# A change to a kernel

A Trainium2 kernel in raw Bass. Each change is traced through the code before it is run; then its result is given, and at the end why.

## The inputs

From the reference program:

~~~python
kernel_name = 'mk_adaln_d1_jaxref_r4_376f7b'
~~~

The reference program's inputs, by name, type and shape:

~~~text
L0_attn_x: float32 [1, 2048, 512]
L0_attn_Q_w: float32 [16, 512, 128]
L0_attn_Q_b: float32 [16, 128]
L0_attn_K_w: float32 [16, 512, 128]
L0_attn_K_b: float32 [16, 128]
L0_attn_V_w: float32 [16, 512, 128]
L0_attn_V_b: float32 [16, 128]
L0_attn_O_w: float32 [16, 128, 512]
L0_attn_O_b: float32 [512]
L0_ffn_Wr: float32 [512, 64]
L0_ffn_router_bias: float32 [64]
L0_ffn_Wg: float32 [64, 512, 128]
L0_ffn_Wu: float32 [64, 512, 128]
L0_ffn_Wd: float32 [64, 128, 512]
L0_ffn_Sg: float32 [2, 512, 512]
L0_ffn_Su: float32 [2, 512, 512]
L0_ffn_Sd: float32 [2, 512, 512]
L0_c: float32 [1, 512]
L0_wmod: float32 [512, 3072]
~~~

## The kernel

This version passes the check below. Parts that the changes do not touch are left out, as marked.

~~~python
from contextlib import ExitStack
import numpy as np
import concourse.bass as bass
from concourse import mybir
F32 = mybir.dt.float32
F32R = mybir.dt.float32r
BF16 = mybir.dt.bfloat16
F16 = mybir.dt.float16
I32 = mybir.dt.int32
U32 = mybir.dt.uint32
ALU = mybir.AluOpType
ACT = mybir.ActivationFunctionType
# ... lines 13 to 22 left out
def adaln_block(nc, x, Q_w, Q_b, K_w, K_b, V_w, V_b, O_w, O_b, Wr, router_bias, Wg, Wu, Wd, Sg, Su, Sd,
                c_in, wmod, out):
    _, S, D = x.shape
    H, _, DH = Q_w.shape
    E, _, HE = Wg.shape
    NS, _, HS = Sg.shape
    TOPK = 4
# ... lines 30 to 42 left out
    with ExitStack() as ctx:
        def sem(name):
            return ctx.enter_context(nc.semaphore(name))
# ... lines 46 to 94 left out
        kT_lo = a.place("kT_lo", [P, S], F32R)
        qT_hi = a.place("qT_hi", [P, 512], F32R)
        qT_lo = a.place("qT_lo", [P, 512], F32R)
        v16_at = a.at
        v16 = a.place("v16", [P, QB, 2, TB, P], F16)
        vT16 = a.place("vT16", [P, 2, 512], F16)
        at_f = a.place("at_f", [P, 512], F32)
        wv_abs = a.place("wv_abs", [P, DC, P], BF16)
        exps_at = a.at
        exps = a.place("exps", [P, TB, S], F32)
        halves_at = a.at
        p_hi16 = a.place("p_hi16", [P, QB, TB, 512], F16)
        p_lo16 = a.place("p_lo16", [P, QB, TB, 512], F16)
        pT_at = a.at
        pT = a.place("pT", [P, PTS, 2, TB, TB, P], F16)
        spare_at = a.at
        assert a.at <= nc.sbuf_usable_end, a.at
        pre = SbufMap(nc, exps_at)
        n1 = pre.place("n1", [P, 2, TB, D], F32)
        h_tmp = pre.place("h_tmp", [P, DC, 512], F32)
        assert pre.at <= halves_at, pre.at
        pre = SbufMap(nc, halves_at)
        wmod_sb = pre.place("wmod_sb", [P, DC, 3 * D], F32)
        sc_bc = pre.place("sc_bc", [P, DC, P], F32)
        mod_tmp = pre.place("mod_tmp", [P, 2, D], F32)
        bias_rows = pre.place("bias_rows", [3 * H, P], F32)
        assert pre.at <= pT_at, pre.at
        x_sb = SbufMap(nc, pT_at).place("x_sb", [P, NT, D], F32)
        HH = TB
        AUS, AFS = 4, 2
        WOS = len(raw)
        assert H == QB * DC and D == 512
        def wo_part(part, hd):
            return (hT_hi, hT_lo)[part][:, hd % DC, D * (hd // DC):D * (hd // DC) + D]
        def wo_raw(hd):
            return raw[hd % WOS][:].rearrange("p c d -> p (c d)")
        EARLY = 6
        a_early = SbufMap(nc, w_at).place("a_early", [P, EARLY, HH, P], F32)
        gob = SbufMap(nc, kqv_at - D * 4).place("gob", [P, D], F32)
        o = SbufMap(nc, kqv_at)
        a_hi, a_lo = [], []
        for i in range(AUS):
            a_hi.append(o.place(f"a_hi{i}", [P, HH, P], F32R))
            a_lo.append(o.place(f"a_lo{i}", [P, HH, P], F32R))
        a_f = o.place("a_f", [P, AFS, HH, P], F32)
        assert o.at <= v16_at, o.at
        acc = SbufMap(nc, pT_at).place("acc", [P, NT, D], F32)
        assert spare_at - pT_at >= NT * D * 4
        h2T_hi = SbufMap(nc, halves_at).place("h2T_hi", [P, DC, S], F32R)
        h2T_lo = SbufMap(nc, exps_at).place("h2T_lo", [P, DC, S], F32R)
        assert exps_at + DC * S * 4 <= halves_at
        assert halves_at + DC * S * 4 <= pT_at
        EX = 4
        GATHS = 4
        f = SbufMap(nc, w_at)
        n2 = f.place("n2", [P, 1, TB, D], F32)
        o_tmp = f.place("o_tmp", [P, D], F32)
        h2_tmp = f.place("h2_tmp", [P, 512], F32)
        s_raw = [SbufMap(nc, kqv_at - 3 * D * 4).place("s_raw0", [P, 3, D], F32)]
        assert f.at <= kqv_at - 3 * D * 4
        s_hi, s_lo = [None] * 3, [None] * 3
        f = SbufMap(nc, kqv_at)
        s_hi[1] = f.place("s_hi1", [P, 3, D], F32R)
        s_lo[1] = f.place("s_lo1", [P, 3, D], F32R)
        xbT = f.place("xbT", [P, 2, D], F32)
        sil_s = f.place("sil_s", [P, 2, 512], F32)
        assert f.at <= v16_at
        f = SbufMap(nc, v16_at)
        s_hi[0] = f.place("s_hi0", [P, 3, D], F32R)
        s_lo[0] = f.place("s_lo0", [P, 3, D], F32R)
        wr_sb = f.place("wr_sb", [P, DC, E], F32)
        assert f.at <= exps_at
        f = SbufMap(nc, hT_at)
        hs_hi = f.place("hs_hi", [P, 2, 512], F32R)
        hs_lo = f.place("hs_lo", [P, 2, 512], F32R)
        wr_hi = f.place("wr_hi", [P, DC, E], F32R)
        wr_lo = f.place("wr_lo", [P, DC, E], F32R)
        logitsT_at = f.at
        logitsT = f.place("logitsT", [E, 2, 512], F32)
        tok_hot = SbufMap(nc, logitsT_at).place("tok_hot", [P, TOPK, NT // 2, E], F16)
        yb_at = f.at
        yb = f.place("yb", [P, EX, D], F32)
        slot_hot = SbufMap(nc, yb_at).place("slot_hot", [P, TOPK, NT // 2, CAP], F16)
        rb_bc = f.place("rb_bc", [P, E], F32)
        w_top = f.place("w_top", [P, NT, TOPK], F32)
        slot_u = f.place("slot_u", [P, NT, TOPK], U32)
        tok_i = f.place("tok_i", [P, NT], I32)
        tok_f = f.place("tok_f", [P, NT], F32)
        table = f.place("table", [P, E], I32)
        tri_bf = f.place("tri_bf", [P, P], BF16)
        ones_bf = f.place("ones_bf", [P, P], BF16)
        tok_now = f.place("tok_now", [P, EX], I32)
        sil_e = f.place("sil_e", [P, 2, P], F32)
        hE = f.place("hE", [P, 2, P], F32)
        routed_experts_at = f.at
        wg_sb = f.place("wg_sb", [P, EX, DC, HE], F32)
        wu_sb = f.place("wu_sb", [P, EX, DC, HE], F32)
        wd_sb = f.place("wd_sb", [P, EX, D], F32)
        experts_end = f.at
        s_hi[2] = f.place("s_hi2", [P, 3, D], F32R)
        s_lo[2] = f.place("s_lo2", [P, 3, D], F32R)
        assert f.at <= w_at, (f.at, w_at)
        xb_at = f.at
        xb = f.place("xb", [P, EX, D], F32)
        s_raw.append(f.place("s_raw1", [P, 3, D], F32))
        assert f.at <= kqv_at - 3 * D * 4
        r = SbufMap(nc, routed_experts_at)
        scores = r.place("scores", [P, NT, E], F32)
        onehot = [r.place(f"onehot{k}", [P, NT, E], BF16) for k in range(TOPK)]
# ... lines 204 to 209 left out
        idx_f = r.place("idx_f", [P, NT, TOPK], F32)
        pos_k = r.place("pos_k", [P, NT, TOPK], F32)
        valid = r.place("valid", [P, NT, TOPK], F32)
        r_tmp = [r.place(f"r_tmp{n}", [P, NT, TOPK], F32) for n in range(2)]
# ... lines 214 to 216 left out
        gath = [SbufMap(nc, at).place(f"gath{i}", [P, TOPK, D], F32) for i, at in enumerate(
            (yb_at, xb_at, routed_experts_at, routed_experts_at + TOPK * D * 4))]
        assert EX >= TOPK and 3 * EX >= 2 * TOPK and len(gath) == GATHS
        c_landed = sem("c_landed")
        mod_landed = [sem(f"mod_landed_{n}") for n in ("sa_ca", "ga", "sb_cb", "gb")]
        x_landed = [sem(f"x_landed{b}") for b in range(QB)]
        rows_landed, ob_landed = sem("rows_landed"), sem("ob_landed")
        raw_landed = [sem(f"raw_landed_{n}") for n in "qkv"]
        consts = sem("consts")
        c_step = sem("c_step")
        c_act = sem("c_act")
        mod_mm, mod_out = sem("mod_mm"), sem("mod_out")
        dve_step = sem("dve_step")
        pool_step = sem("pool_step")
        pool_waited, sp_waited, dve_waited = sem("pool_waited"), sem("sp_waited"), sem("dve_waited")
        tile_stat = sem("tile_stat")
        ln_stats, ln_rstd, ln_norm = sem("ln_stats"), sem("ln_rstd"), sem("ln_norm")
        ln_turned, ln_mod, ln_split = sem("ln_turned"), sem("ln_mod"), sem("ln_split")
        exps_clear = sem("exps_clear")
        w_hi, w_split, bias_ready = sem("w_hi"), sem("w_split"), sem("bias_ready")
        abs_ready, v_bound, at_scaled = sem("abs_ready"), sem("v_bound"), sem("at_scaled")
        v_scaled_half, v_scaled, abs_half = sem("v_scaled_half"), sem("v_scaled"), sem("abs_half")
        gen_done, gen_hi, gen_out = sem("gen_done"), sem("gen_hi"), sem("gen_out")
        strip_done, strip_out = sem("strip_done"), sem("strip_out")
        row_logits, row_probs = sem("row_logits"), sem("row_probs")
        rsum_scaled, rinv_ready = sem("rsum_scaled"), sem("rinv_ready")
        p_hi, p_lo = sem("p_hi"), sem("p_lo")
        p_turned = [sem(f"p_turned{i}") for i in range(PTS)]
        v_turned, pv_group = sem("v_turned"), sem("pv_group")
        at_ready, at_stored = sem("at_ready"), sem("at_stored")
        wo_landed = [sem(f"wo_landed{i}") for i in range(WOS)]
        wo_hi_ready, wo_split = sem("wo_hi_ready"), sem("wo_split")
        gob_ready, xo_landed, resid = sem("gob_ready"), [sem(f"xo_landed{b}") for b in range(QB)], sem("resid")
        a_landed = [sem(f"a_landed{i}") for i in range(AFS)]
        a_early_landed = [sem(f"a_early_landed{i}") for i in range(EARLY)]
        a_hi_ready, a_split, a_used = sem("a_hi_ready"), sem("a_split"), sem("a_used")
        o_out, o_summed = sem("o_out"), sem("o_summed")
        sw_landed = [sem(f"sw_landed{i}") for i in range(2)]
        wr_landed, rb_landed = sem("wr_landed"), sem("rb_landed")
        wr_hi_ready, wr_split = sem("wr_hi_ready"), sem("wr_split")
        sw_scaled, sw_hi, sw_split = sem("sw_scaled"), sem("sw_hi"), sem("sw_split")
        n2_stored = sem("n2_stored")
        logitsT_mm, logitsT_out = sem("logitsT_mm"), sem("logitsT_out")
        logits_mm, r_shift, r_exp, picked_ready, pos_mm, routed = (
            sem("logits_mm"), sem("r_shift"), sem("r_exp"), sem("picked_ready"), sem("pos_mm"), sem("routed"))
        experts_known, tok_hot_ready, slot_hot_ready, table_mm, table_ready = (
            sem("experts_known"), sem("tok_hot_ready"), sem("slot_hot_ready"), sem("table_mm"), sem("table_ready"))
        gate_done, silu_done, up_done = sem("gate_done"), sem("silu_done"), sem("up_done")
        hs_whole, hs_hi_ready, hs_split = sem("hs_whole"), sem("hs_hi_ready"), sem("hs_split")
        down_done, down_out, chunk_done = sem("down_done"), sem("down_out"), sem("chunk_done")
        e_landed = [sem(f"e_landed{i}") for i in range(EX)]
        xb_landed = [sem(f"xb_landed{i}") for i in range(EX)]
        tok_ready = sem("tok_ready")
        xb_turned, xbT_ready = sem("xb_turned"), sem("xbT_ready")
        e_gu, e_silu, e_h = sem("e_gu"), sem("e_silu"), sem("e_h")
        e_down, yb_ready = sem("e_down"), sem("yb_ready")
        yb_stored = [sem(f"yb_stored{i}") for i in range(EX)]
        g_landed = [sem(f"g_landed{i}") for i in range(GATHS)]
        gath_free, combined = sem("gath_free"), sem("combined")
        out_stored = sem("out_stored")
        order = [(kind, j) for j in range(QB) for kind in "qkv"]
        NG = len(order)
        G = {u: n for n, u in enumerate(order)}
        GROUPS = QB * (QB + 1) // 2
        SLOT_USES = [len(range(i, GROUPS, PTS)) for i in range(PTS)]
        def nth(kind, j, h):
            return h * NG + (G[kind, j] + 1)
        def bank_of(kind, j):
            return gen[G[kind, j] % GENS]
        def units(j):
            return TB * (j + 1)
        def strips_before(j):
            return sum(units(i) for i in range(j))
        def groups_before(j):
            return j * (j + 1) // 2
        def slot_of(j, g):
            return (groups_before(j) + g) % PTS
        def slot_turned(j, g, h):
            n = groups_before(j) + g
            return h * (4 * 16 * SLOT_USES[n % PTS]) + 4 * 16 * (n // PTS + 1)
        def slot_free(n, h):
            before = n + GROUPS - PTS if n >= PTS else n + (GROUPS - 1 - n) // PTS * PTS
            return h * GROUPS + (before + 1)
        def summed(j, g, h):
            return h * GROUPS + (GROUPS + groups_before(j) + g + 1)
        NSTRIP = strips_before(QB)
        assert NG % GENS == 0 and NSTRIP % STRIPS == 0
        def score_units(j):
            return [(t, ch, 512 if ch < j else (t + 1) * P) for t in range(TB) for ch in range(j + 1)]
        def stages(h, last):
            todo = [(h, 1, (h, 0), (h, 2)), (h, 2, (h, 1), (h, 3))]
            if last:
                return todo + [(h, 3, (h, 2), None)]
            return todo + [(h, 3, (h, 2), (h + 1, 0)), (h + 1, 0, (h, 3), (h + 1, 1))]
        UNITS = NT * H // HH
        TU = H // HH
        def a_rows(u):
            return a_early[:, u] if u < EARLY else a_f[:, u % AFS]
        def ln2_bank(b, ch):
            return strip[ch] if b < QB - 1 else gen[ch % 2]
        CB = 3
        MOE_CHUNKS = (3, 4)
        AFTER0 = MOE_CHUNKS[-1] + 1
        BEFORE = [(c, b) for b in range(QB) for c in range(CB)]
        AFTER = [(c, b) for b in range(QB) for c in range(AFTER0, SC)]
        EU = E // (len(MOE_CHUNKS) * QB)
        UNIT_MOE = len(BEFORE)
        UNIT_AFTER = UNIT_MOE + len(MOE_CHUNKS) * QB
        OUT_MOE, OUT_AFTER = NT, NT + len(MOE_CHUNKS) * NT
        def raw_of(c):
            return (0, c) if c <= 2 else (c % 2, c // 2 + 1 if c % 2 == 0 else c // 2 - 1)
# ... lines 328 to 331 left out
        SUMS = [strip[2], pv, gen[0], gen[1]]
        GATE_UP_AFTER = GATE_UP + [(strip[0], strip[1])]
        e_turn, e_gateup, e_out = gen[0], strip[0:2], strip[2]
        r_logitsT = (strip[0], strip[1], strip[1], strip[1])
        assert EU % EX == 0 and EU >= 2 * TB
        ROUTING = {1: [("scores", 0)], 2: [("best", 0), ("scores", 1)], 3: [("experts", 0)],
                   4: [("pick", 0), ("best", 1)], 5: [("experts", 1)], 6: [("pick", 1), ("place", 0)],
                   7: [("place2", 0), ("rows", 0)], 8: [("place", 1)], 9: [("place2", 1), ("rows", 1)],
                   10: [("table", 1)]}
        PLACES = {5: 0, 7: 1}
        TABLES = {8: 0, 10: 1}
        block = ctx.enter_context(nc.Block())
        @block.sync
        def _(sp):
            def wait_alone(semaphore, value):
                sp.wait_ge(semaphore, value)
                sp.sem_inc(sp_waited, 1)
            sp.dma_start(c_col[:], c_in.rearrange("o (c p) -> p (o c)", p=P),
                         allow_slow_non_contiguous=True).then_inc(c_landed, 16)
            wm = wmod.rearrange("(c p) n -> p c n", p=P)
            xt = x.rearrange("o (t p) d -> p (o t) d", p=P)
            w_dram = [w.rearrange("h (c p) d -> h p c d", p=P) for w in (Q_w, K_w, V_w)]
            def load_x(b):
                sp.dma_start(x_sb[:, TB * b:TB * b + TB, :], xt[:, TB * b:TB * b + TB, :]).then_inc(x_landed[b], 16)
            for n, bias in enumerate((Q_b, K_b, V_b)):
                sp.dma_start(bias_rows[H * n:H * n + H, :], bias).then_inc(rows_landed, 16)
            sp.dma_start(wmod_sb[:, :, 0:2 * D], wm[:, :, 0:2 * D]).then_inc(mod_landed[0], 16)
            load_x(0)
            load_x(1)
            for n in range(3):
                sp.dma_start(raw[n][:], w_dram[n][0]).then_inc(raw_landed[n], 16)
            load_x(2)
            load_x(3)
            sp.dma_start(wmod_sb[:, :, 2 * D:3 * D], wm[:, :, 2 * D:3 * D]).then_inc(mod_landed[1], 16)
            sp.wait_ge(mod_mm, 3)
            sp.dma_start(wmod_sb[:, :, 0:2 * D], wm[:, :, 3 * D:5 * D]).then_inc(mod_landed[2], 16)
            sp.wait_ge(mod_mm, 4)
            sp.dma_start(wmod_sb[:, :, 2 * D:3 * D], wm[:, :, 5 * D:6 * D]).then_inc(mod_landed[3], 16)
            def load_weights(h):
                for n in range(3):
                    sp.wait_ge(w_split, h * 3 + (n + 1))
                    sp.dma_start(raw[n][:], w_dram[n][bass.ds(h + 1, 1)].rearrange("o p c d -> (o p) c d")
                                 ).then_inc(raw_landed[n], 16)
            def turn_pair(h, j, r, g, part):
                rows = (p_hi16, p_lo16)[part][:, g, 2 * r:2 * r + 2, :].rearrange("p t c -> p (t c)")
                out = pT[:, slot_of(j, g), part, 2 * r:2 * r + 2].rearrange("p t k q -> p (t k) q")
                sp.dma_start_transpose(out, rows).then_inc(p_turned[slot_of(j, g)], 16)
            def turn_first_rows(h, j):
                wait_alone(p_hi, h * NT + (TB * j + 2))
# ... lines 381 to 386 stand in the diff
            def turn_last_rows(h, j):
                wait_alone(p_hi, h * NT + (TB * j + 4))
                for g in range(j + 1):
                    if g == QB - 1:
                        turn_pair(h, j, 0, g, 1)
                    turn_pair(h, j, 1, g, 0)
                    if g == 0:
                        wait_alone(p_lo, h * NT + (TB * j + 4))
                    turn_pair(h, j, 1, g, 1)
            def turn_values(h, j, ready):
                wait_alone(gen_out, nth("v", j, ready) + GENS)
                if j == 0 and not (isinstance(h, int) and h == 0):
                    wait_alone(pv_group, h * GROUPS + (groups_before(QB - 1) + 1))
                sp.dma_start_transpose(v16[:, j].rearrange("p n t d -> p (n t) d"), vT16[:].rearrange("p n c -> p (n c)")
                                       ).then_inc(v_turned, 16)
            def store_at(h, j):
                wait_alone(at_ready, h * QB + (j + 2))
                sp.dma_start(at_dram[bass.ds(h, 1), :, 512 * j:512 * j + 512].rearrange("o p s -> (o p) s"), at_f[:]
                             ).then_inc(at_stored, 16)
            def stage(h, j, prev, nxt):
                if j == 0:
# ... lines 408 to 420 stand in the diff
                if hd < WOS:
                    sp.wait_ge(w_split, 3 * H)
# ... lines 423 to 434 stand in the diff
                load_wo(hd)
            turn_first_rows(H - 1, 2)
            for hd in range(9, 12):
                load_wo(hd)
            turn_last_rows(H - 1, 2)
            store_at(H - 1, 1)
            turn_values(H - 1, 3, H - 1)
            load_wo(12)
            at_parts = at_dram.rearrange("(n h) p s -> n p h s", h=HH)
            def load_a(u):
                i, part = u // TU, u % TU
                src = at_parts[part][:, :, P * i:P * i + P]
                if u < EARLY:
                    sp.dma_start(a_early[:, u], src).then_inc(a_early_landed[u], 16)
                    return
                if u >= EARLY + AFS:
                    sp.wait_ge(a_split, u - AFS + 1)
                sp.dma_start(a_f[:, u % AFS], src).then_inc(a_landed[u % AFS], 16)
            def load_xo(b):
                sp.dma_start(acc[:, TB * b:TB * b + TB, :], xt[:, TB * b:TB * b + TB, :]).then_inc(xo_landed[b], 16)
            n2v = n2_dram.rearrange("(b t p) d -> b p t d", p=P, t=TB)
            def store_n2(b):
                sp.wait_ge(ln_norm, NT + TB * b + TB)
                sp.dma_start(n2v[b], n2[:, 0]).then_inc(n2_stored, 16)
            def load_chunk(c, parts=(GATE, UP, DOWN)):
                if c in (1, 2):
                    sp.wait_ge(sw_split, c)
                if c >= 4:
                    sp.wait_ge(sw_split, c - 1)
                s, cols = c // (SC // NS), slice(c % (SC // NS) * P, c % (SC // NS) * P + P)
                buf = raw_of(c)[0]
                for part in parts:
                    if part == DOWN:
                        sp.dma_start(s_raw[buf][:, DOWN, :], Sd[s][cols, :]).then_inc(sw_landed[buf], 16)
                    else:
                        sp.dma_start(s_raw[buf][:, part, :].rearrange("p (c h) -> p c h", c=DC),
                                     (Sg, Su)[part][s].rearrange("(c p) h -> p c h", p=P)[:, :, cols]
                                     ).then_inc(sw_landed[buf], 16)
            h, j = H - 1, QB - 1
            sp.wait_ge(gen_done, nth("v", j, h))
            sp.wait_ge(at_stored, 16 * (QB * h + 2))
            for u in range(EARLY):
                load_a(u)
            for hd in range(13, H):
                load_wo(hd)
            turn_first_rows(h, j)
            sp.wait_ge(strip_done, NSTRIP * H)
            for u in range(EARLY, EARLY + AFS):
                load_a(u)
            turn_last_rows(h, j)
# ... lines 485 to 549 left out
        def _(pool):
# ... lines 551 to 611 left out
                split_lo(0, h + 1)
                split_lo(1, h + 1)
                value_weight_sizes(h + 1)
                split_lo(2, h + 1)
                take_bias(h + 1)
            for hd in range(H):
                pool.wait_ge(gen_done, nth("v", hd // DC, H - 1))
                pool.wait_ge(wo_landed[hd % WOS], 16 * (hd // WOS + 1))
                nc.gpsimd.tensor_copy(wo_part(0, hd), wo_raw(hd)).then_inc(wo_hi_ready, 1)
                pool.wait_ge(wo_hi_ready, hd + 1)
                nc.gpsimd.tensor_tensor(wo_part(1, hd), wo_raw(hd), wo_part(0, hd).bitcast(F32), ALU.subtract
                                        ).then_inc(wo_split, 1)
            pool.wait_ge(ob_landed, 16)
            nc.gpsimd.tensor_tensor(gob[:], ga_bc[:], gob[:], ALU.mult).then_inc(gob_ready, 1)
            pool.wait_ge(gob_ready, 1)
            for i in range(NT):
                pool.wait_ge(xo_landed[i // TB], 16)
                nc.gpsimd.tensor_tensor(acc[:, i, :], acc[:, i, :], gob[:], ALU.add).then_inc(resid, 1)
            for b in range(QB):
                ln_scales(NT, b)
            pool.wait_ge(a_used, UNITS)
            link(nc.gpsimd.memset(tri_bf[:], 0.0))
            nc.gpsimd.affine_select(out=tri_bf[:], in_=tri_bf[:], compare_op=ALU.is_ge, fill=1.0, base=0,
                                    pattern=[[-1, P]], channel_multiplier=1).then_inc(consts, 1)
            nc.gpsimd.memset(ones_bf[:], 1.0).then_inc(consts, 1)
            nc.gpsimd.iota(iota_i[:], [[1, CAP]], base=0, channel_multiplier=0).then_inc(consts, 1)
            link(nc.gpsimd.iota(tok_i[:], [[P, NT]], base=0, channel_multiplier=1))
            link(nc.gpsimd.tensor_copy(tok_f[:], tok_i[:]))
            half = NT // 2
            for s in range(2):
                tiles = slice(half * s, half * s + half)
                pool.wait_ge(experts_known, s + 1)
                if s == 1:
                    pool.wait_ge(table_mm, TOPK)
                for k in range(TOPK):
                    nc.gpsimd.tensor_tensor(tok_hot[:, k], onehot[k][:, tiles],
                                            tok_f[:, tiles].unsqueeze(2).to_broadcast([P, half, E]), ALU.mult
                                            ).then_inc(tok_hot_ready, 1)
            pool.wait_ge(table_ready, 1)
            pool.wait_ge(n2_stored, 16 * QB)
            with pool.Fori(0, E // EX) as g:
                for i in range(EX):
                    wait_alone(xb_turned, g * EX + (i + 1))
                    nc.gpsimd.tensor_copy(tok_now[:, i:i + 1], table[:, bass.ds(g * EX + i, 1)]).then_inc(tok_ready, 1)
                    wait_alone(tok_ready, g * EX + (i + 1))
                    nc.gpsimd.indirect_dma_start(
                        out=xb[:, i, :], out_offset=None, in_=n2_dram,
                        in_offset=bass.IndirectOffsetOnAxis(ap=tok_now[:, i:i + 1], axis=0)).then_inc(xb_landed[i], 16)
            for i in range(EX):
                pool.wait_ge(yb_stored[i], 16 * (E // EX + 1))
# ... lines 662 to 669 stand in the diff
                    ).then_inc(g_landed[t % GATHS], 16)
        @block.scalar
        def _(act):
            act.wait_ge(c_landed, 16)
            nc.scalar.activation(c_exp[:], c_col[:], ACT.Exp, scale=-1.0).then_inc(c_act, 1)
            def ln_modulate(b):
                for ch in range(DC):
                    act.wait_ge(ln_turned, DC * b + ch + 1)
                    if b >= 1:
                        act.wait_ge(ln_split, DC * (b - 1) + ch + 1)
                    nc.scalar.activation(hT_hi[:, ch, 512 * b:512 * b + 512], strip[ch][:], ACT.Identity,
                                         bias=modT[:, ch:ch + 1], scale=scale_a[:, ch:ch + 1])
                    nc.scalar.activation(h_tmp[:, ch, :], strip[ch][:], ACT.Identity,
                                         bias=modT[:, ch:ch + 1], scale=scale_a[:, ch:ch + 1]).then_inc(ln_mod, 1)
            def split_hi(n):
                nc.scalar.activation(w_hi_t[n][:], raw[n][:], ACT.Copy).then_inc(w_hi, 1)
            def gen_hi_of(kind, j, h):
                act.wait_ge(gen_done, nth(kind, j, h))
                src = bank_of(kind, j)
                if kind == "q":
                    act.wait_ge(bias_ready, h + 1)
                    ins = nc.scalar.activation(qT_hi[:], src[:], ACT.Identity, bias=bias_now[:, 0:1])
                elif kind == "k":
                    ins = nc.scalar.activation(kT_hi[:, 512 * j:512 * j + 512], src[:], ACT.Identity,
                                               bias=bias_now[:, 1:2])
                else:
                    act.wait_ge(v_scaled, h + 1)
                    if not (isinstance(h, int) and h == 0 and j == 0):
                        act.wait_ge(v_turned, h * (16 * QB) + 16 * j)
                    ins = nc.scalar.activation(vT16[:, 0, :], src[:], ACT.Copy, scale=v_scale[:, 0:1])
                ins.then_inc(gen_hi, 1)
            def exp_row(h, j, t):
                act.wait_ge(row_logits, h * NT + (TB * j + t + 1))
                row = exps[:, t, 0:(TB * j + t + 1) * P]
                nc.scalar.activation(row, row, ACT.Exp, bias=nbias[:, t:t + 1],
                                     accum_out=rsum[:, t:t + 1]).then_inc(row_probs, 1)
            def probs_hi(h, j, prev, t):
                if t == 0 and prev is not None:
                    for g in range(min(j, prev[1]) + 1):
                        act.wait_ge(p_turned[slot_of(prev[1], g)], slot_turned(prev[1], g, prev[0]))
                act.wait_ge(rinv_ready, h * NT + (TB * j + t + 1))
                row = exps[:, t, 0:512 * (j + 1)].rearrange("p (g c) -> p g c", c=512)
                nc.scalar.activation(p_hi16[:, 0:j + 1, t, :], row, ACT.Copy, scale=rinv[:, t:t + 1]).then_inc(p_hi, 1)
            def attended(h, j):
                act.wait_ge(pv_group, summed(j, j, h))
                act.wait_ge(at_stored, h * (16 * QB) + 16 * (j + 1))
                act.wait_ge(at_scaled, h * 2 + 2)
                nc.scalar.activation(at_f[:], pv[:], ACT.Identity, bias=at_bias[:, 0:1], scale=at_scale[:, 0:1]
                                     ).then_inc(at_ready, 1)
            def take_at_scale(h):
                act.wait_ge(v_scaled, h + 1)
                act.wait_ge(bias_ready, h + 1)
                act.wait_ge(at_ready, h * QB + 1)
                nc.scalar.activation(at_scale[:], v_most[:], ACT.Copy, scale=1.0 / PSCALE).then_inc(at_scaled, 1)
                nc.scalar.activation(at_bias[:], bias_now[:, 2:3], ACT.Copy).then_inc(at_scaled, 1)
            def stage(h, j, prev, nxt):
                if nxt is not None and nxt[1] == 0:
# ... lines 727 to 734 left out
                if j == 0:
                    exp_row(h, j, 2)
                    exp_row(h, j, 3)
                    gen_hi_of("q", nxt[1], nxt[0])
                    gen_hi_of("k", nxt[1], nxt[0])
# ... lines 740 to 748 left out
                if prev is not None:
                    attended(*prev)
                if j == 0:
                    take_at_scale(h)
                    gen_hi_of("v", nxt[1], nxt[0])
                elif nxt is not None:
                    for kind in "qkv":
                        gen_hi_of(kind, nxt[1], nxt[0])
# ... lines 757 to 770 left out
            with act.Fori(0, H - 1) as h:
                for hh, j, prev, nxt in stages(h, False):
                    stage(hh, j, prev, nxt)
            for hh, j, prev, nxt in stages(H - 1, True)[0:2]:
                stage(hh, j, prev, nxt)
# ... lines 776 to 893 left out
        def _(dve):
# ... lines 895 to 935 left out
            def gen_out_of(kind, j, h):
# ... lines 937 to 941 left out
                elif kind == "k":
# ... lines 943 to 989 left out
            def stage(h, j, nxt):
# ... lines 991 to 998 left out
                if j == 0:
                    row_inverse(h, j, 2)
                    row_inverse(h, j, 3)
                    gen_out_of("q", nxt[1], nxt[0])
                    gen_out_of("k", nxt[1], nxt[0])
# ... lines 1004 to 1012 left out
                if nxt is not None:
                    hn, jn = nxt
# ... lines 1015 to 1069 left out
            with dve.Fori(0, H - 1) as h:
                for hh, j, prev, nxt in stages(h, False):
                    stage(hh, j, nxt)
            for hh, j, prev, nxt in stages(H - 1, True)[0:2]:
                stage(hh, j, nxt)
# ... lines 1075 to 1134 left out
            for i in range(NT):
# ... lines 1136 to 1141 left out
                elif i + 1 < NT:
# ... lines 1143 to 1172 left out
            def shared_units(first, outs, pairs, gate_up, chunks, beside):
                ends = max(c for c, b in pairs)
                for step, (c, b) in enumerate(pairs + [(None, None)]):
                    done = pairs[step - 1][1] if step >= 1 and pairs[step - 1][0] == ends else None
                    n = first + step
                    for part in range(2):
                        if done is not None:
                            for t in range(2 * part, 2 * part + 2):
                                shared_out(outs + done * TB + t, done * TB + t, SUMS[t])
                        if part == 0 and c is not None:
                            shared_mult(n, n % 2, gate_up[n % len(gate_up)][1])
                    if c is not None:
# ... lines 1185 to 1216 left out
            def route_experts(s):
# ... lines 1218 to 1225 left out
                link(nc.vector.tensor_copy(idx_f[:, m], idx[:, m, 0:TOPK]))
                for k in range(TOPK):
# ... lines 1228 to 1230 left out
            def route_pick(s):
# ... lines 1232 to 1235 left out
                link(nc.vector.tensor_reduce(total[:, m], vals[:, m, 0:TOPK], AX_X, ALU.add))
                link(nc.vector.reciprocal(inv4[:, m], total[:, m]))
                link(nc.vector.tensor_tensor(w_top[:, m], vals[:, m, 0:TOPK],
                                             inv4[:, m].unsqueeze(2).to_broadcast([P, half, TOPK]), ALU.mult))
            def route_place(s, picks=(0, 1)):
# ... lines 1241 to 1244 left out
                for k in picks:
                    link(nc.vector.tensor_tensor(prod[:, m], onehot[k][:, m], pos[:], ALU.mult))
                    link(nc.vector.tensor_reduce(pos_k[:, m, k], prod[:, m], AX_X, ALU.add))
                    if s == 1 and k == 0:
                        dve.wait_ge(table_mm, TOPK)
# ... lines 1250 to 1258 left out
                link(nc.vector.tensor_scalar(t0[:, m], pos_k[:, m], float(CAP - 1), None, ALU.min))
                link(nc.vector.scalar_tensor_tensor(t1[:, m], idx_f[:, m], float(CAP), t0[:, m], ALU.mult, ALU.add))
                nc.vector.tensor_copy(slot_u[:, m], t1[:, m]).then_inc(routed, 1)
            def route_table(s):
                dve.wait_ge(table_mm, TOPK * s + TOPK)
                nc.vector.tensor_copy(table[:], strip[0][:, 0:E]).then_inc(table_ready, 1)
            def ffn_beside(step):
                if step == 0:
                    for ch in range(DC):
                        ln2_lo(3, ch)
                for part, s in ROUTING.get(step, ()):
                    {"scores": route_scores, "best": route_best, "experts": route_experts, "pick": route_pick,
                     "place": route_place, "place2": route_place2, "rows": route_rows, "table": route_table}[part](s)
            dve.sem_inc(xb_turned, EX)
            dve.sem_inc(yb_ready, EX)
            dve.sem_inc(gath_free, GATHS)
            for i in range(EX):
                dve.sem_inc(yb_stored[i], 16)
            shared_units(0, 0, BEFORE, GATE_UP, {0: 2, 10: 3}, ffn_beside)
            def expert_mult(e, i):
                dve.wait_ge(e_silu, e + 1)
                nc.vector.tensor_tensor(hE[:, i % 2, :], e_gateup[i % 2][:, P:2 * P], sil_e[:, i % 2, :], ALU.mult
                                        ).then_inc(e_h, 1)
            def expert_out(e, i, uses):
                dve.wait_ge(e_down, e + 1)
                dve.wait_ge(yb_stored[i % EX], uses * 16 + 16)
                nc.vector.tensor_tensor(yb[:, i % EX, :], e_out[:], gb_bc[:], ALU.mult).then_inc(yb_ready, 1)
            for m, c in enumerate(MOE_CHUNKS):
                scale_chunk(c + 1)
                split_chunk_lo(c + 1)
                with dve.Fori(0, QB) as b:
                    first = b * EU + m * QB * EU
                    use = b * (EU // EX) + m * QB * (EU // EX)
                    n = b + (UNIT_MOE + m * QB)
                    o = b * TB + (OUT_MOE + m * NT)
                    for i in range(EU):
                        expert_mult(first + i, i)
                        if i == 0:
                            shared_mult(n, 0, GATE_UP[0][1])
                        if i == 2:
                            shared_lo(n, 0)
                        if i >= 1:
                            expert_out(first + (i - 1), i - 1, use + (i - 1) // EX)
                        if i >= EU - TB + 1:
                            t = i - (EU - TB + 1)
                            shared_out(o + t, b * TB + t, DOWNS[t % 2])
                    shared_out(o + (TB - 1), b * TB + (TB - 1), DOWNS[(TB - 1) % 2])
                    expert_out(first + (EU - 1), EU - 1, use + (EU - 1) // EX)
            def combine_beside(step):
                if step not in COMBINE:
                    return
                dve.wait_ge(down_out, OUT_AFTER + step // (SC - AFTER0) * TB)
                for t in COMBINE[step]:
                    dve.wait_ge(g_landed[t % GATHS], (t // GATHS + 1) * 16 * TOPK)
                    for k in range(TOPK):
                        link(nc.vector.scalar_tensor_tensor(acc[:, t, :], gath[t % GATHS][:, k, :], w_top[:, t, k:k + 1],
                                                            acc[:, t, :], ALU.mult, ALU.add))
                    dve.sem_inc(combined, 1)
                    dve.sem_inc(gath_free, 1)
            for c in (6, 7):
                scale_chunk(c)
                split_chunk_lo(c)
            shared_units(UNIT_AFTER, OUT_AFTER, AFTER, GATE_UP_AFTER, {}, combine_beside)
        @block.tensor
        def _(pe):
            def matmul3(o, a_hi, a_lo, b_hi, b_lo, start, stop):
                nc.tensor.matmul(o, a_hi, b_hi, start=start, stop=False)
                nc.tensor.matmul(o, a_hi, b_lo, start=False, stop=False)
                return nc.tensor.matmul(o, a_lo, b_hi, start=False, stop=stop)
            def mod_rows(o, part):
                for ch in range(DC):
                    last = nc.tensor.matmul(o[:], sc_bc[:, ch, :], wmod_sb[:, ch, part * D:part * D + D],
                                            start=ch == 0, stop=ch == DC - 1)
                last.then_inc(mod_mm, 1)
            def ln_turn(b):
                for ch in range(DC):
                    if b >= 1:
                        pe.wait_ge(ln_mod, DC * (b - 1) + ch + 1)
                    for t in range(TB):
                        if ch == 0:
                            pe.wait_ge(ln_norm, TB * b + t + 1)
                        last = nc.tensor.transpose(strip[ch][:, P * t:P * t + P], n1[:, b % 2, t, P * ch:P * ch + P],
                                                   ident[:])
                    last.then_inc(ln_turned, 1)
            def project(kind, j, h):
                n = "qkv".index(kind)
                pe.wait_ge(gen_out, nth(kind, j, h))
                o = bank_of(kind, j)
                if kind == "q":
                    pe.wait_ge(ln_split, DC * (j + 1))
                if j == 0:
                    pe.wait_ge(w_split, h * 3 + (n + 1))
                for ch in range(DC):
                    cols = slice(512 * j, 512 * j + 512)
                    last = matmul3(o[:], w_hi_t[n][:, ch, :], w_lo_t[n][:, ch, :],
                                   hT_hi[:, ch, cols], hT_lo[:, ch, cols], ch == 0, ch == DC - 1)
                last.then_inc(gen_done, 1)
            def value_bound(h, o):
                pe.wait_ge(abs_ready, h + 1)
                for ch in range(DC):
                    last = nc.tensor.matmul(o, wv_abs[:, ch, :], h_most_bf[:, ch:ch + 1], start=ch == 0,
                                            stop=ch == DC - 1)
                last.then_inc(v_bound, 1)
            def score(h, j):
                pe.wait_ge(gen_out, nth("k", j, h) + GENS)
                for n, (t, ch, w) in enumerate(score_units(j)):
                    u = strips_before(j) + n
                    pe.wait_ge(strip_out, h * NSTRIP + (u + 1))
# ... lines 1367 to 1393 left out
            def stage(h, j, prev, nxt):
                score(h, j)
                if j == 0:
                    project("q", *reversed(nxt))
                    project("k", *reversed(nxt))
                if prev is not None:
# ... lines 1400 to 1403 left out
                if nxt is not None:
                    hn, jn = nxt
# ... lines 1406 to 1439 left out
            with pe.Fori(0, H - 1) as h:
                for hh, j, prev, nxt in stages(h, False):
                    stage(hh, j, prev, nxt)
            for hh, j, prev, nxt in stages(H - 1, True):
                stage(hh, j, prev, nxt)
            pe.wait_ge(gen_out, NG * H + GENS)
            for i in range(NT):
# ... lines 1447 to 1450 left out
                for hd in range(H):
                    u = TU * i + hd // HH
                    if hd % HH == 0:
                        pe.wait_ge(a_split, u + 1)
                    if i == 0:
                        pe.wait_ge(wo_split, hd + 1)
                    last = matmul3(gen[i % GENS][:], a_hi[u % AUS][:, hd % HH, :], a_lo[u % AUS][:, hd % HH, :],
                                   wo_part(0, hd), wo_part(1, hd), hd == 0, hd == H - 1)
                    if hd % HH == HH - 1:
# ... lines 1460 to 1500 left out
            def slots(s):
                for k in range(TOPK):
                    pe.wait_ge(tok_hot_ready, TOPK * s + k + 1)
                    pe.wait_ge(slot_hot_ready, TOPK * s + k + 1)
                    for t in range(half):
                        last = nc.tensor.matmul(strip[0][:, 0:E], slot_hot[:, k, t, :], tok_hot[:, k, t, :],
                                                start=s == 0 and k == 0 and t == 0,
                                                stop=s == 1 and k == TOPK - 1 and t == half - 1)
# ... lines 1509 to 1522 left out
            def shared_units(first, outs, pairs, gate_up, beside):
                begins, ends = min(c for c, b in pairs), max(c for c, b in pairs)
                def down(n, c, b, t):
# ... lines 1526 to 1532 left out
                    elif b == QB - 1 and t == TB - 1 and outs == 0:
                        last.then_inc(chunk_done, 1)
                for step, (c, b) in enumerate(pairs + [(None, None)]):
                    n = first + step
                    lag = len(gate_up) if step >= 1 else 1
                    if c is not None:
# ... lines 1539 to 1549 left out
                    if c is not None:
# ... lines 1551 to 1641 left out
~~~

## The check

Each version is built for the chip and then run in the instruction-level simulator with its race detector on. The run must end, and the outputs must be finite and agree with the reference within bounds. A version can fail by a data race, a semaphore race, a deadlock, NaN or inf, wrong values, a read of memory that it has not written, or a refusal by the build. The simulator fills memory that was never written with NaN and refuses most reads of bytes that still belong to an earlier tile. The race detector takes semaphore waits and drains, with what follows from them, as order. Queue order serves between TensorE's matmuls and transposes, except in the row-tile case below; on another engine it does not order a compute instruction's write after an earlier compute instruction's read, whatever the distance. It also counts as data races, when nothing orders them, two engines on one PSUM bank and 32-partition quadrant, reads included; two matmuls from different row tiles of one tiling mode into one bank and quadrant; and two Pool instructions in which different Q7 cores both read or both write the same 16 partitions, the cores being counted from each operand's start partition. A wait on an engine's compute instruction covers its earlier compute instructions. Most reads of SBUF or PSUM bytes last written under another tensor's name are refused, padding included.

## Change 1, to the kernel above

~~~diff
--- before.py
+++ after.py
@@ -381,6 +381,8 @@
                 for g in range(j + 1):
                     wait_alone(pv_group, slot_free(groups_before(j) + g, h))
                     turn_pair(h, j, 0, g, 0)
+                if j == 1:
+                    turn_values(h, 1, h)
                 wait_alone(p_lo, h * NT + (TB * j + 2))
                 for g in range(min(j + 1, QB - 1)):
                     turn_pair(h, j, 0, g, 1)
@@ -408,13 +410,14 @@
                     turn_values(h, 0, h)
                 turn_first_rows(h, j)
                 turn_last_rows(h, j)
+                if j == 1:
+                    load_weights(h)
                 if prev is not None:
                     store_at(*prev)
-                if nxt is not None and nxt[1] > 0:
+                if nxt is not None and nxt[1] > 1:
                     turn_values(*nxt, nxt[0])
             stage(0, 0, None, (0, 1))
             with sp.Fori(0, H - 1) as h:
-                load_weights(h)
                 for hh, j, prev, nxt in stages(h, False):
                     stage(hh, j, prev, nxt)
             def load_wo(hd):
@@ -423,12 +426,10 @@
                 else:
                     sp.wait_ge(wo_split, hd - WOS + 1)
                 sp.dma_start(wo_raw(hd), O_w[hd]).then_inc(wo_landed[hd % WOS], 16)
-            for hd in range(0, 3):
+            turn_first_rows(H - 1, 1)
+            turn_last_rows(H - 1, 1)
+            for hd in range(6):
                 load_wo(hd)
-            turn_first_rows(H - 1, 1)
-            for hd in range(3, 6):
-                load_wo(hd)
-            turn_last_rows(H - 1, 1)
             store_at(H - 1, 0)
             turn_values(H - 1, 2, H - 1)
             for hd in range(6, 9):
@@ -662,8 +663,10 @@
             for t in range(NT):
                 pool.wait_ge(gath_free, t + 1)
                 for k in range(TOPK):
-                    if k == TOPK // 2 and t >= 1:
-                        pool.wait_ge(g_landed[(t - 1) % GATHS], 16 * TOPK * ((t - 1) // GATHS + 1))
+                    if k >= 2:
+                        pool.wait_ge(g_landed[t % GATHS], 16 * (TOPK * (t // GATHS) + k - 1))
+                    elif t >= 1:
+                        pool.wait_ge(g_landed[(t - 1) % GATHS], 16 * (TOPK * ((t - 1) // GATHS) + TOPK - 1 + k))
                     nc.gpsimd.indirect_dma_start(
                         out=gath[t % GATHS][:, k, :], out_offset=None, in_=yb_dram,
                         in_offset=bass.IndirectOffsetOnAxis(ap=slot_u[:, t, k:k + 1], axis=0)
~~~

### Trace

**Step 1. The diff, hunk by hunk.**
- Hunk 1, `turn_first_rows`: for `j == 1` the transpose of `vT16` into `v16[:, 1]` is issued between the part-0 turns and the `p_lo` wait. It touches `gen_out`, `v_turned`, `vT16`, `v16`.
- Hunk 2, SP `stage` and loop: `load_weights(h)` moves from the loop top to after `turn_last_rows` at `j == 1`. The tail `turn_values` now runs for `nxt[1] > 1` only. It touches `raw`, `w_split`, `raw_landed`.
- Hunk 3, last head: `load_wo(0..5)` all follow both row turns of (H-1, 1). It touches `raw`, `wo_landed`, `wo_split`.
- Hunk 4, Pool gathers: the single wait at `k == TOPK // 2` becomes a wait before nearly every gather. It touches `g_landed[0..3]`, `gath`.

**Step 2. Is every value transpose still issued once and in order?** `stage(0, 0, None, (0, 1))` formerly issued v0 and v1; it now issues v0 only. A loop trip runs j=1 (v1 inside the first rows, v2 at the end because nxt=(h,2)), j=2 (v3), j=3 (nxt is 0, none), then (h+1, 0), where v0 is issued at its start. For the last head, `turn_first_rows(H - 1, 1)` issues v1, then `turn_values(H - 1, 2, H - 1)` follows. The order is v0, v1, v2, v3 in every head, so `v_turned` reaches 64 per head as before. `turn_values` is defined below its caller but is called only after definition.

**Step 3. Is `v16[:, 1]` free when overwritten?** Its last reader in head h-1 is the j=3 PV sum. SP stage (h, 0) ends with `store_at(*prev)` for (h-1, 3), which waits `at_ready`; ACT raises that after `pv_group >= summed(j, j, h)`. The v1 turn comes later still on SP, behind that wait.

**Step 4. Is `vT16` stable while v1 is turned?** The next writer is ACT `gen_hi_of("v", 2, h)`, which waits `v_turned >= h * 64 + 32`, the full count of v0 and v1. DVE's half of `vT16` for v2 stands in left-out lines. The source is ready by `wait_alone(gen_out, nth("v", 1, h) + GENS)`. All transposes stay on SP's one stream, so the crossbar hazard between streams does not arise.

**Step 5. Can the later v1 turn close a cycle?** SP now waits for `p_hi >= h * NT + 6` before it. ACT waits for v1 in stage (h, 1) at `gen_hi_of("v", 2, h)`. If ACT's `probs_hi` for rows 0 and 1 of (h, 1) stood after that call, neither would move. The `probs_hi` calls are in left-out lines. Lines 740 to 748 precede `attended(*prev)` and the generators, and `exp_row` calls are printed just above; that place is plausible but not shown. The `slot_free` waits need previous-head sums or, at most, PV of (h, 0), which uses v0. No cycle appears in the printed lines; some risk remains.

**Step 6. Do the weights arrive in time and over free bytes?** `load_weights(h)` runs for h = 0..H-2, once per trip, loading head h+1. Its waits `w_split >= 3h + n + 1` move with it, so the Pool reads of head h are covered. The first projection with new weights is `project("q", 0, h+1)`, issued by stage (h, 3). ACT may overwrite `w_hi_t` only after head h's j=3 projections, which come in stage (h, 2). The load after the (h, 1) turns thus comes earlier than its users need.

**Step 7. The last head's output weights.** `load_wo(0)` waits `w_split >= 3 * H`. With WOS = len(raw) = 3 from the three loads, `load_wo(3)` waits `wo_split >= 1`, and `load_wo(5)` waits 3. Pool reaches these after `gen_done` of v0 and its own landed weights 0 to 2, already issued by then. Nothing in `turn_first_rows(H - 1, 1)` needs Pool's output weights. Hunk 3 only delays.

**Step 8. The gather waits, t = 0.** TOPK is 4, GATHS is 4. Each gather ends in `.then_inc(g_landed[t % GATHS], 16)`.
- k=0: only `gath_free >= 1`; issued.
- k=1: `t >= 1` is false, no wait; issued. Two gathers are now in flight on `g_landed[0]`.
- k=2: waits `g_landed[0] >= 16 * (0 + 1)` = 16.

Which increments can bring 16? Gather 0 adds 16 and gather 1 adds 16, and nothing orders their completions. Pool's queue order is issue order only. The Trainium skill's DMA page says two DMAs in flight on one semaphore let a lower threshold pass on a mixture of their engines' increments, and that DMAs through the same engine are not ordered in completion. So 16 can be met by gather 1 alone, or by parts of both. That is a wait different increments can meet.

**Step 9. Middle and last trips.** At t=0, k=3 the wait is 32 with gathers 0, 1 and 2 possibly outstanding, since the previous wait proved neither complete: 32 can come from any two. At t=1, k=0 waits `g_landed[0] >= 48` with all four issued; any three meet it. At t=1, k=1 waits 64, the full count, which is sound. At t=5, k=2 the wait is `g_landed[1] >= 16 * (4 + 1)` = 80, after 64 from t=1 landed, again with two in flight. At t=15, k=3 the wait is `g_landed[3]` at 16*(12 + 2) = 224 of 256. The removed wait asked for 64 times a whole number, after all four gathers of tile t-1: a full count with nothing else able to raise it yet.

**Step 10. Does some other wait order gathers 0 and 1?** `gath_free >= t + 1` comes before both and concerns DVE. DVE's combine waits `(t // GATHS + 1) * 16 * TOPK`, the full count, so `gath` data stay correct and no value is wrong. None of these stands between gather 0 and gather 1. The passing code gives `xb_landed[i]` and `yb_stored[i]` one semaphore per slot. The intermediate threshold is unprotected on every schedule.

**Step 11. Could the gather waits hang?** Each threshold is at most the count already issued: 16 with 32 issued, 32 with 48, 48 and 64 with 64. They all become true, so the gathers cannot stall on them.

**Step 12. Weighing.** The SP reordering holds on the printed lines, with one cycle possibility depending on unseen ACT order. The gather throttling is certain: first at t=0, k=2, `g_landed[0] >= 16` with two unordered 16-increments pending. The data are unharmed, so the likely report is against the semaphore itself. The forecast is a semaphore race; a deadlock from step 5 is the second possibility.

Verdict before the run: it fails with a semaphore race (chance of passing: 17 in 100).

### Result

The version failed with a semaphore race.

~~~text
SemaphoreRace: Pool (I-1345) waits for semaphore $236 g_landed0 >= 16, which can be met by Pool (I-1339) (incremented it to 16) and also by Pool (I-1342) (incremented it to 32): on hardware the wait may pass after either.
~~~

## Trying a fix

Step 8 found this: `g_landed0 >= 16` is the k=2 wait at t=0, met by I-1339 or I-1342. Waits one gather short recur every tile. Repair: whole counts at k=0 and k=2, keeping the two-in-flight bound without new semaphores.

~~~diff
--- before.py
+++ after.py
@@ -664,8 +664,8 @@
                 pool.wait_ge(gath_free, t + 1)
                 for k in range(TOPK):
-                    if k >= 2:
-                        pool.wait_ge(g_landed[t % GATHS], 16 * (TOPK * (t // GATHS) + k - 1))
-                    elif t >= 1:
-                        pool.wait_ge(g_landed[(t - 1) % GATHS], 16 * (TOPK * ((t - 1) // GATHS) + TOPK - 1 + k))
+                    if k == TOPK // 2:
+                        pool.wait_ge(g_landed[t % GATHS], 16 * (TOPK * (t // GATHS) + k))
+                    elif k == 0 and t >= 1:
+                        pool.wait_ge(g_landed[(t - 1) % GATHS], 16 * TOPK * ((t - 1) // GATHS + 1))
                     nc.gpsimd.indirect_dma_start(
                         out=gath[t % GATHS][:, k, :], out_offset=None, in_=yb_dram,
~~~

At t=0, k=2 the wait becomes 32 with exactly gathers 0 and 1 issued; gathers 2 and 3 come after it on Pool. The next tile waits for 64, again every increment issued. No threshold exceeds its issued count, so these waits cannot hang. At most two gathers stay in flight. The remaining risk is a fault in the moved SP turns and loads, whose partners partly stand in left-out lines. Chance of passing: 83 in 100.

The patched version passed the check.

The run confirms that counting both issued gathers cures the race; it was not run on a chip. The patch gives up the rolling throttle: gathers go in pairs, so the third of a tile can no longer overlap the second, nor the next tile's first overlap this tile's last. DVE's waits and the semaphores stay as they were. The moved SP turns and loads passed with it, but no hunk was tested alone.

## Why change 1 failed

The deciding rule is in the message and in the DMA page of the Trainium skill: two DMAs in flight on one semaphore can meet a lower threshold between them. Between such DMAs, an uncounted increment is safe only when ordered after the wait or after the counted increments. The old wait asked for all of a tile's increments, before anything else could raise that semaphore.

On a chip the Pool wait could pass early, but these waits only limit how many gathers are outstanding. The bytes are guarded by DVE's full-count wait and by `gath_free`, so the results should hold (not run). Whether further pending gathers could overfill the descriptor space is not shown.

The trace in hindsight. The forecast was right, and by the true cause. Step 8 decided it, and steps 9 and 11 hold on a recount. Step 5 rested on left-out ACT lines, and step 6 placed the overwrite of `w_hi_t` by lines left out: `split_hi` is printed, but its calls and any wait before them are not. The patched version keeps the reordered SP code unchanged and its run ended, so the possible cycle of step 5 did not occur, and the moved `turn_values` and `load_weights` calls passed the check.

To carry over. When a wait that counted a whole batch of DMAs on one semaphore becomes a per-DMA throttle, check for each threshold how many of those DMAs may be in flight; a threshold below the full issued count is safe only where the uncounted DMAs are ordered after the counted increments. Otherwise raise it to that count, or give each DMA slot its own semaphore.
